# A change to a kernel

A Trainium2 kernel in raw Bass. Each change is traced through the code before it is run; then its result is given, and at the end why.

## The inputs

From the reference program:

~~~python
kernel_name = 'mk_seq_postln_d1_jaxref_r4_5794e5'
~~~

The reference program's inputs, by name, type and shape:

~~~text
L0_attn_x: float32 [16, 512, 256]
L0_attn_w_in: float32 [768, 256]
L0_attn_w_out: float32 [256, 256]
L0_ffn_wf: float32 [256, 256]
L0_ffn_uf: float32 [256, 256]
L0_ffn_bf: float32 [256]
L0_ffn_wi: float32 [256, 256]
L0_ffn_ui: float32 [256, 256]
L0_ffn_bi: float32 [256]
L0_ffn_wc: float32 [256, 256]
L0_ffn_uc: float32 [256, 256]
L0_ffn_bc: float32 [256]
L0_ffn_wo: float32 [256, 256]
L0_ffn_uo: float32 [256, 256]
L0_ffn_bo: float32 [256]
L0_ffn_in_c: float32 [256]
~~~

## The kernel

This version passes the check below. Parts that the changes do not touch are left out, as marked.

~~~python
import numpy as np
import concourse.bass as bass
from concourse import mybir
from contextlib import ExitStack
B, S, E = 16, 512, 256
H = 16
D = E // H
WIN = 128
NB = S // WIN
KC = E // 128
QUADS = H // 4
EPS = 1e-5
MASKED = -1e30
ROWS_Q = ((0, 0, 2), (2 * D, 0, 1))
ROWS_K = ((0, 0, 1), (D, 0, 2))
ROW_TILE = 3 * D
N_TILES = 8
ROW_BIAS = ROW_TILE + N_TILES
ROW_MAX = ROW_BIAS + 2
K_MAXIMA = ROW_MAX
K_SCORES = ROW_MAX + 1
PITCH = D + 1
VCOLS = H * PITCH + 16
STACK_DMAS = 8
PEELED = 6
MAXROW_DMAS = 2
def build(nc, x, xt, w_in, w_out, w_gates, u_gates, b_gates, w_o, u_o, b_o, in_c, pos_bias, tile_rows, out):
    F32, F32R, BF16 = mybir.dt.float32, mybir.dt.float32r, mybir.dt.bfloat16
    ACT, ALU, AX = mybir.ActivationFunctionType, mybir.AluOpType, mybir.AxisListType
    ctx = ExitStack()
    with ctx:
        def sb(name, shape, dt=F32):
            return ctx.enter_context(nc.sbuf_tensor(name, shape, dt))
        def sem(name):
            return ctx.enter_context(nc.semaphore(name))
# ... lines 36 to 41 left out
        Qs = sb("Qs", [128, H // 2, S], F32R)
        Ks = sb("Ks", [128, H // 2, S], F32R)
        qk_parts = sb("qk_parts", [128, 2, 2, 2, S], F32R)
        Vp = sb("Vp", [128, NB, VCOLS])
        Pt = sb("Pt", [128, 4, 2 * S])
        xt_raw = sb("xt_raw", [128, KC, S])
        xT = sb("xT", [128, 2, KC, S], F32R)
        max_q = sb("max_q", [128, 16])
# ... lines 50 to 70 left out
        bo_sb = sb("bo_sb", [128, E])
        minus_half = sb("minus_half", [128, NB])
        ident = sb("ident", [128, 128])
        ident_bf = sb("ident_bf", [128, 128], BF16)
        ident_r = sb("ident_r", [128, 128], F32R)
        mask = sb("mask", [128, 2, 2, 32], BF16)
        pos_raw = sb("pos_raw", [H, S])
        pos_parts = sb("pos_parts", [H, 2, S], F32R)
        tiles_raw = sb("tiles_raw", [N_TILES, 2, S])
        tiles_r = sb("tiles_r", [N_TILES, 2, S], F32R)
        banks = [ctx.enter_context(nc.psum_tensor(f"bank{i}", [128, S], F32)) for i in range(8)]
        MX, SC, CTX = banks[0:2], banks[2:4], banks[4]
        X, Y, Z = banks[5:8]
# ... lines 84 to 89 left out
        x1_dram = nc.dram_tensor("x1_dram", [B, S, E], F32).ap()
        parts_dram = nc.dram_tensor("parts_dram", [2, 2, H // 2, 2, D, S], F32).ap()
        tok = "(n p) e -> p n e"
        win_in, weights_in, small_in, pos_in = sem("win_in"), sem("weights_in"), sem("small_in"), sem("pos_in")
# ... lines 94 to 97 left out
        posrow = sem("posrow")
        out_sem = [sem(f"out{i}") for i in range(4)]
        const_ready, const_step, mem_ready, v_ones, w_hi, w_lo, c_init = (
            sem(n) for n in ("const_ready", "const_step", "mem_ready", "v_ones", "w_hi", "w_lo", "c_init"))
        pos_split, pos_hi, c0_hi, c0_lo = sem("pos_split"), sem("pos_hi"), sem("c0_hi"), sem("c0_lo")
        waits_passed = sem("waits_passed")
        bias_ready = sem("bias_ready")
        mx_ready, sc_ready, mt_ready, pv_ready, ct_ready, v_ready, qk_ready, ot_ready, op_ready, xt_ready, f_ready = (
            sem(n) for n in ("mx_ready", "sc_ready", "mt_ready", "pv_ready", "ct_ready", "v_ready", "qk_ready",
                             "ot_ready", "op_ready", "xt_ready", "f_ready"))
        exp_done, ctx_done, maxrow_done, v_done, qkhi_done, othi_done, x1hi_done, gate_done, chi_done, xhi_done = (
            sem(n) for n in ("exp_done", "ctx_done", "maxrow_done", "v_done", "qkhi_done", "othi_done", "x1hi_done",
                             "gate_done", "chi_done", "xhi_done"))
        red_done, rden_done, o_done, qklo_done, otlo_done, y_done, stat_done, mv_done, x1_done = (
            sem(n) for n in ("red_done", "rden_done", "o_done", "qklo_done", "otlo_done", "y_done",
                             "stat_done", "mv_done", "x1_done"))
# ... lines 114 to 121 left out
        STAGED = ((Win, w_stage[:, 0:1536]), (Wout, w_stage[:, 1536:2048]), (Wg, w_stage[:, 2048:3584]),
                  (Wo, w_stage[:, 3584:4096]), (Ug, gate[:, :, :].rearrange("p a b -> p (a b)")), (Uo, ctx_raw[:, :]))
        own_wait = (nc.gpsimd.engine, nc.sync.engine)
        def real(t):
            return not isinstance(t, int) or 0 <= t < B
        def wait(eng, s, per, t, k):
            if isinstance(t, int):
                if t < 0:
                    return
                k, t = (per, B - 1) if t >= B else (k, t)
                if per * t + k <= 0:
                    return
            eng.wait_ge(s, per * t + k)
            if not isinstance(t, int) and eng.engine in own_wait:
                stand_alone(eng)
        def stand_alone(eng):
            eng.sem_inc(waits_passed, 1)
        def before(t, g):
            return (t, g - 1) if g else (t - 1, QUADS - 1)
        def freed(eng, t, *users):
            for s, per, dt, k in (users if isinstance(t, int) else users[:1]):
                wait(eng, s, per, t + dt, k)
        LAST_GATES = (*MX, *SC, CTX)
        def gate_bank(t, k, bank):
            return LAST_GATES[k] if isinstance(t, int) and t == B - 1 and k < len(LAST_GATES) else bank
        def head(g, hh):
            h = 4 * g + hh
            return 64 * (h % 2), h // 2
        def steps(eng, step, last=B):
            for t in range(PEELED):
                step(t, t // 4, t % 4)
            rounds = (last - PEELED) // 4
            with eng.Fori(0, rounds) as r:
                for i in range(PEELED, PEELED + 4):
                    step(4 * r + i, r + i // 4, i % 4)
            for t in range(4 * rounds + PEELED, B):
                step(t, t // 4, t % 4)
        @block.sync
        def _(sp):
            v = "(c p) n -> p c n"
            sp.dma_start(xt_raw[:, :, :], xt[0].rearrange("(c p) s -> p c s", p=128)).then_inc(xt_in, 16)
            sp.dma_start(w_stage[:, 0:1536].rearrange("p (c n) -> p c n", c=KC), w_in.rearrange(v, p=128)).then_inc(win_in, 16)
            sp.dma_start(pos_raw[:, :], pos_bias).then_inc(pos_in, 16)
            sp.dma_start(tiles_raw[:, :, :], tile_rows).then_inc(pos_in, 16)
            sp.dma_start(bias_raw[:, :, :], b_gates).then_inc(small_in, 16)
            sp.dma_start(inc_sb[:, :], in_c).then_inc(small_in, 16)
            sp.dma_start(bo_sb[:, :], b_o).then_inc(small_in, 16)
            sp.dma_start(w_stage[:, 1536:2048].rearrange("p (c n) -> p c n", c=KC), w_out.rearrange(v, p=128)).then_inc(weights_in, 16)
            sp.dma_start(w_stage[:, 2048:3584].rearrange("p (c n) -> p c n", c=KC), w_gates.rearrange(v, p=128)).then_inc(weights_in, 16)
            sp.dma_start(w_stage[:, 3584:4096].rearrange("p (c n) -> p c n", c=KC), w_o.rearrange(v, p=128)).then_inc(weights_in, 16)
            sp.dma_start(gate[:, :, :].rearrange("p a b -> p (a b)").rearrange("p (c n) -> p c n", c=KC),
                         u_gates.rearrange(v, p=128)).then_inc(weights_in, 16)
            sp.dma_start(ctx_raw[:, :].rearrange("p (c n) -> p c n", c=KC), u_o.rearrange(v, p=128)).then_inc(weights_in, 16)
            def constant_rows():
                sp.wait_ge(pos_split, 2)
                for par in range(2):
                    r = 64 * par + ROW_TILE
                    for which, dst in enumerate((Qs, Ks)):
                        sp.dma_start(dst[r:r + N_TILES, :, :].bitcast(F32),
                                     tiles_r[:, which, :].bitcast(F32).unsqueeze(1).to_broadcast([N_TILES, H // 2, S])).then_inc(posrow, 16)
                    for part in range(2):
                        r = 64 * par + ROW_BIAS + part
                        sp.dma_start(Ks[r:r + 1, :, :].bitcast(F32),
                                     pos_parts[H // 2 * par:H // 2 * (par + 1), part, :].bitcast(F32)).then_inc(posrow, 16)
            def parts_to_dram(t, c):
                wait(sp, stacked[c], 16 * STACK_DMAS, t - 1, 16 * STACK_DMAS)
                for which in range(2):
                    wait(sp, qklo_done, 4, t, 2 * c + which + 1)
                    for part in range(2):
                        sp.dma_start(parts_dram[c, which, :, part, :, :],
                                     qk_parts[:, c, which, part, :].bitcast(F32)).then_inc(parts_out[c][which], 16)
            def stack(t, c):
                wait(sp, sc_ready, 32, t - 1, 16 * c + 16)
                for which in range(2):
                    wait(sp, parts_out[c][which], 32, t, 32)
                for which, (dst, groups) in enumerate(((Qs, ROWS_Q), (Ks, ROWS_K))):
                    src = parts_dram[c, which].rearrange("(b o) l d s -> o (l d) b s", o=2)
                    for odd in range(2):
                        for r, part, n in groups:
                            sp.dma_start(dst[64 * odd + r:64 * odd + r + n * D, 4 * c:4 * c + 4, :].bitcast(F32),
                                         src[odd, part * D:(part + n) * D, :, :]).then_inc(stacked[c], 16)
            def max_to_stack(t, g):
                wait(sp, maxrow_done, 4, t, g + 1)
                for odd in range(2):
                    r = 64 * odd + ROW_MAX
                    sp.dma_start(Qs[r:r + 1, 2 * g:2 * g + 2, :].bitcast(F32),
                                 max_rows[8 * odd:8 * odd + 8, :].bitcast(F32)).then_inc(maxrow[g], 16)
            def iteration(t):
                if real(t + 1):
                    wait(sp, xlo_done, 2, t, 2)
                    sp.dma_start(xt_raw[:, :, :], xt[t + 1].rearrange("(c p) s -> p c s", p=128)).then_inc(xt_in, 16)
                if real(t - 1):
                    wait(sp, y_done, 2, t - 2, 2)
                    sp.dma_start(x_res[:, :, :], x[t - 1].rearrange(tok, p=128)).then_inc(xres_in, 16)
                if real(t):
                    max_to_stack(t, 0)
                    parts_to_dram(t, 1)
                    stack(t, 1)
                    max_to_stack(t, 1)
                if real(t - 1):
                    wait(sp, x1_done, 4, t - 1, 4)
                    sp.dma_start(x1_dram[t - 1].rearrange(tok, p=128), y[:, :, :]).then_inc(x1_out, 16)
                if real(t):
                    if real(t + 1):
                        parts_to_dram(t + 1, 0)
                    max_to_stack(t, 2)
                    if real(t + 1):
                        stack(t + 1, 0)
                    max_to_stack(t, 3)
# ... lines 231 to 243 left out
            def load(t, i):
                sp.dma_start(ring[i], x1_dram[t].rearrange(tok, p=128)).then_inc(x1_in[i], 16)
# ... lines 246 to 259 left out
        def _(pool):
            gp = nc.gpsimd
            gp.memset(Qs[:, :, :].bitcast(F32), 1.0).then_inc(mem_ready, 1)
            gp.memset(ident[:, :], 0.0).then_inc(const_step, 1)
            gp.memset(mask[:, :, :, :], 0.0).then_inc(const_step, 1)
            gp.memset(minus_half[:, :], -0.5).then_inc(const_step, 1)
            pool.wait_ge(const_step, 3)
            gp.affine_select(out=ident[:, :], in_=ident[:, :], compare_op=ALU.not_equal, fill=1.0, base=0,
                             pattern=[[-1, 128]], channel_multiplier=1).then_inc(const_step, 1)
            gp.memset(mask[:, 0, 0, :], MASKED).then_inc(const_step, 1)
            for m in range(4):
                own, prev = mask[32 * m:32 * m + 32, :, 1, :], mask[32 * m:32 * m + 32, 1, 0, :]
                pool.wait_ge(const_step, 5 + 2 * m)
                gp.affine_select(out=own, in_=own, compare_op=ALU.is_ge, fill=MASKED, base=0,
                                 pattern=[[0, 2], [-1, 32]], channel_multiplier=1).then_inc(const_step, 1)
                pool.wait_ge(const_step, 6 + 2 * m)
                gp.affine_select(out=prev, in_=prev, compare_op=ALU.is_ge, fill=MASKED, base=0,
                                 pattern=[[1, 32]], channel_multiplier=-1).then_inc(const_step, 1)
            pool.wait_ge(const_step, 13)
            gp.tensor_copy(ident_bf[:, :], ident[:, :]).then_inc(const_ready, 1)
            gp.tensor_copy(ident_r[:, :], ident[:, :]).then_inc(const_ready, 1)
            gp.memset(Vp[:, :, :], 1.0).then_inc(v_ones, 1)
            def window(t, g, hh):
                p4 = Pt[:, hh, :].rearrange("p (j c) -> p j c", c=256)
                wait(pool, exp_done, 32, t, 8 * g + 2 * hh + 2)
                gp.affine_select(out=p4[:, :, 0:128], in_=p4[:, :, 0:128], compare_op=ALU.is_ge, fill=0.0, base=0,
                                 pattern=[[0, 4], [1, 128]], channel_multiplier=-1)
                gp.affine_select(out=p4[:, 0:3, 128:256], in_=p4[:, 0:3, 128:256], compare_op=ALU.is_ge, fill=0.0, base=0,
                                 pattern=[[0, 3], [-1, 128]], channel_multiplier=1).then_inc(masked_done, 1)
            def inverse_std(t):
                wait(pool, mv_done, 4, t, 4)
                gp.tensor_scalar(var_eps[:, :], mean_var[:, 0, :, 1], EPS, None, ALU.add).then_inc(vareps_done, 1)
                wait(pool, vareps_done, 1, t, 1)
                wait(pool, x1_done, 4, t - 1, 4)
                gp.tensor_tensor(rstd[:, 0, :], var_eps[:, :], minus_half[:, :], ALU.pow).then_inc(rstd_done, 1)
            def iteration(t):
                for g in range(QUADS):
                    pt, pg = before(t, g)
                    if real(pt):
                        for hh in range(4):
                            window(pt, pg, hh)
                    if g == 1 and real(t - 1):
                        inverse_std(t - 1)
# ... lines 303 to 327 left out
        def _(act):
            sc = nc.scalar
            def weights_hi(n):
                dst, src = STAGED[n]
                sc.activation(dst[:, 0, :, :].rearrange("p a b -> p (a b)"), src, ACT.Copy).then_inc(w_hi, 1)
            def x_hi(t, c):
                if c == 0:
                    wait(act, xt_in, 16, t, 16)
                    wait(act, v_ready, 2, t - 1, 2)
                sc.activation(xT[:, 0, c, :], xt_raw[:, c, :], ACT.Copy).then_inc(xhi_done, 1)
            def qk_hi(t, k, bank):
                wait(act, parts_out[k // 2][k % 2], 32, t - 1, 32)
                wait(act, qk_ready, 4, t, k + 1)
                sc.activation(qk_parts[:, k // 2, k % 2, 0, :], bank[:, :], ACT.Copy,
                              scale=float(D) ** -0.5 if k % 2 == 0 else 1.0).then_inc(qkhi_done, 1)
            def v_out(t, half, bank):
                if half == 0:
                    wait(act, pv_ready, 4, t - 1, 4)
                wait(act, v_ready, 2, t, half + 1)
                sc.activation(Vp[:, 2 * half:2 * half + 2, 0:H * PITCH].rearrange("p n (h d) -> p n h d", d=PITCH)[:, :, :, 0:D],
                              bank[:, :].rearrange("p (n h d) -> p n h d", n=2, h=H), ACT.Copy).then_inc(v_done, 1)
            def exps(t, g, hh):
                if hh == 0:
                    wait(act, pv_ready, 4, t, g)
                for a, n in enumerate((S, S - WIN)):
                    wait(act, sc_ready, 32, t, 8 * g + 2 * hh + a + 1)
                    sc.activation(Pt[:, hh, S * a:S * a + n], SC[a][:, 0:n], ACT.Exp).then_inc(exp_done, 1)
            def max_row(t, g):
                pt, pg = before(t, g)
                wait(act, maxrow[pg], 16 * MAXROW_DMAS, pt, 16 * MAXROW_DMAS)
                wait(act, mt_ready, 4, t, g + 1)
                sc.activation(max_rows[:, :], CTX[0:16, 0:128], ACT.Copy, scale=-1.0).then_inc(maxrow_done, 1)
            def ctx_out(t, g):
                wait(act, pv_ready, 4, t, g + 1)
                wait(act, ct_ready, 4, t, g)
                sc.activation(ctx_raw[:, :], CTX[:, :], ACT.Copy).then_inc(ctx_done, 1)
            def ot_hi(t, c, bank):
                if c == 0:
                    wait(act, op_ready, 2, t - 1, 2)
                wait(act, ot_ready, 2, t, c + 1)
                sc.activation(oT[:, 0, c, :], bank[:, :], ACT.Copy).then_inc(othi_done, 1)
            def x1_hi(t, c, bank):
                if c == 0:
                    wait(act, f_ready, 6, t - 1, 6)
                wait(act, xt_ready, 2, t, c + 1)
                sc.activation(x1T[:, 0, c, :], bank[:, :], ACT.Copy).then_inc(x1hi_done, 1)
# ... lines 374 to 383 left out
            def c_hi(t):
                wait(act, f_ready, 6, t, 6)
                for j in range(KC):
                    wait(act, c_done, 2, t, j + 1)
                    sc.activation(cT[:, 0, j, :], c2[:, j, :], ACT.Copy, scale=0.5).then_inc(chi_done, 1)
            def iteration(t):
                p1, p2, n1, now = real(t - 1), real(t - 2), real(t + 1), real(t)
                if p1: exps(t - 1, 3, 0)
                if p2: gates(t - 2, 4, Y)
                if p1: exps(t - 1, 3, 1)
                if p2: gates(t - 2, 5, Z)
                if p1: exps(t - 1, 3, 2)
                if now: qk_hi(t, 2, X)
                if p1: exps(t - 1, 3, 3)
                if now: max_row(t, 0)
                if now: qk_hi(t, 3, Y)
                if p1: ctx_out(t - 1, 3)
                if p2: c_hi(t - 2)
                if now: exps(t, 0, 0)
                if now: v_out(t, 0, X)
                if now: exps(t, 0, 1)
                if p1:
                    ot_hi(t - 1, 0, Z)
                    ot_hi(t - 1, 1, X)
                if now: exps(t, 0, 2)
                if now: v_out(t, 1, Y)
                if n1: x_hi(t + 1, 0)
                if now: exps(t, 0, 3)
                if n1: x_hi(t + 1, 1)
                if now: max_row(t, 1)
                if now: ctx_out(t, 0)
                if now: exps(t, 1, 0)
                if now: exps(t, 1, 1)
                if n1: qk_hi(t + 1, 0, Z)
                if now: exps(t, 1, 2)
                if p1:
                    x1_hi(t - 1, 0, Y)
                    x1_hi(t - 1, 1, Z)
                if now: exps(t, 1, 3)
                if n1: qk_hi(t + 1, 1, X)
                if now: max_row(t, 2)
                if p1: gates(t - 1, 0, Y)
                if now: ctx_out(t, 1)
                if now: exps(t, 2, 0)
                if now: exps(t, 2, 1)
                if p1: gates(t - 1, 1, X)
                if now: exps(t, 2, 2)
                if p1: gates(t - 1, 2, Y)
                if now: exps(t, 2, 3)
                if now: max_row(t, 3)
                if now: ctx_out(t, 2)
                if p1: gates(t - 1, 3, X)
# ... lines 436 to 450 left out
                x_hi(0, c)
            act.wait_ge(win_in, 16)
            weights_hi(0)
            act.wait_ge(pos_in, 32)
            sc.activation(tiles_r[:, :, :], tiles_raw[:, :, :], ACT.Copy).then_inc(pos_split, 1)
            sc.activation(pos_parts[:, 0, :], pos_raw[:, :], ACT.Copy).then_inc(pos_hi, 1)
            qk_hi(0, 0, Z)
            qk_hi(0, 1, X)
# ... lines 459 to 463 left out
            for j in range(KC):
                sc.activation(cT[:, 0, j, :], c2[:, j, :], ACT.Copy, scale=0.5).then_inc(c0_hi, 1)
            act.wait_ge(v_ones, 1)
            act.wait_ge(w_lo, 6)
# ... lines 468 to 474 left out
            def hi2(t, i):
                if not isinstance(t, int) or t >= 2:
                    act.wait_ge(o2_ready, 2 * t - 2)
                for c in range(KC):
                    act.wait_ge(t2_ready, 2 * t + (c + 1))
                    sc.activation(parts2[i][:, 0, c, :], banks[2 * i + c][:, :], ACT.Copy).then_inc(t2hi, 1)
# ... lines 481 to 490 left out
            def layernorm2(t, i):
                act.wait_ge(sh2, t + 1)
                z = z_ring[i % 4]
                for n in range(NB):
                    sc.activation(z[:, n, :], z[:, n, :], ACT.Identity, bias=shift[:, i % 2, n:n + 1],
                                  scale=rstd[:, i % 2, n:n + 1]).then_inc(fin2, 1)
# ... lines 497 to 504 left out
        def _(dve):
            ve = nc.vector
            def minus_hi(out_, in_, hi, scale=1.0):
                return ve.scalar_tensor_tensor(out_, in_, scale, hi.bitcast(F32), op0=ALU.mult, op1=ALU.subtract)
            def weights_lo(n):
                dst, src = STAGED[n]
                dve.wait_ge(w_hi, n + 1)
                minus_hi(dst[:, 1, :, :].rearrange("p a b -> p (a b)"), src,
                         dst[:, 0, :, :].rearrange("p a b -> p (a b)")).then_inc(w_lo, 1)
            def x_lo(t, c):
                wait(dve, xhi_done, 2, t, c + 1)
                minus_hi(xT[:, 1, c, :], xt_raw[:, c, :], xT[:, 0, c, :]).then_inc(xlo_done, 1)
            def qk_lo(t, k, bank):
                wait(dve, qkhi_done, 4, t, k + 1)
                minus_hi(qk_parts[:, k // 2, k % 2, 1, :], bank[:, :], qk_parts[:, k // 2, k % 2, 0, :],
                         float(D) ** -0.5 if k % 2 == 0 else 1.0).then_inc(qklo_done, 1)
            def maxima(t, g, hh):
                if hh == 0:
                    wait(dve, mt_ready, 4, t, g)
                for a in range(2):
                    wait(dve, mx_ready, 32, t, 8 * g + 2 * hh + a + 1)
                    at = 8 * (hh % 2) + 4 * (hh // 2) + 2 * a
                    ve.tensor_reduce(out=max_q[:, at:at + 2],
                                     in_=MX[a][:, :].rearrange("p (n k) -> p n k", n=2), axis=AX.X, op=ALU.max).then_inc(red_done, 1)
            def normalise(t, g, bank):
                c4 = bank[:, :].rearrange("p (n h d) -> p n h d", n=NB, h=4)
                wait(dve, ct_ready, 4, t, g + 1)
                wait(dve, o_done, 4, t, g)
                ve.reciprocal(rden[:, :].rearrange("p (n h) -> p n h", n=NB), c4[:, :, :, D]).then_inc(rden_done, 1)
                wait(dve, rden_done, 4, t, g + 1)
                wait(dve, ot_ready, 2, t - 1, 2)
                o4 = o_tok[:, :, 4 * D * g:4 * D * (g + 1)].rearrange("p n (h d) -> p n h d", h=4)
                r4 = rden[:, :].rearrange("p (n h) -> p n h", n=NB).unsqueeze(3).to_broadcast([128, NB, 4, D])
                ve.tensor_tensor(o4, c4[:, :, :, 0:D], r4, ALU.mult).then_inc(o_done, 1)
            def ot_lo(t, c, bank):
                wait(dve, othi_done, 2, t, c + 1)
                minus_hi(oT[:, 1, c, :], bank[:, :], oT[:, 0, c, :]).then_inc(otlo_done, 1)
# ... lines 542 to 557 left out
            def layernorm(t):
                wait(dve, rstd_done, 1, t, 1)
                for n in range(NB):
                    ve.tensor_scalar(y[:, n, :], y[:, n, :], mean_var[:, 0, n, 0:1], rstd[:, 0, n:n + 1],
                                     ALU.subtract, ALU.mult).then_inc(x1_done, 1)
            def x1_lo(t, c, bank):
                wait(dve, x1hi_done, 2, t, c + 1)
                minus_hi(x1T[:, 1, c, :], bank[:, :], x1T[:, 0, c, :]).then_inc(x1lo_done, 1)
# ... lines 566 to 574 left out
            def c_lo(t):
                for j in range(KC):
                    wait(dve, chi_done, 2, t, j + 1)
                    minus_hi(cT[:, 1, j, :], c2[:, j, :], cT[:, 0, j, :], 0.5).then_inc(clo_done, 1)
            def iteration(t):
                p1, p2, n1, now = real(t - 1), real(t - 2), real(t + 1), real(t)
                if now:
                    for hh in range(4):
                        maxima(t, 0, hh)
                if p1: normalise(t - 1, 2, Z)
                if now: qk_lo(t, 2, X)
                if p2: update(t - 2, 1)
                if now: qk_lo(t, 3, Y)
                if now: maxima(t, 1, 0)
                if p1: normalise(t - 1, 3, Z)
                if p2: c_lo(t - 2)
                if now: maxima(t, 1, 1)
                if p1:
                    ot_lo(t - 1, 0, Z)
                    ot_lo(t - 1, 1, X)
                if now: maxima(t, 1, 2)
                if now: maxima(t, 1, 3)
                if n1: x_lo(t + 1, 0)
                if p1: residual(t - 1, 0, Z)
                if n1: x_lo(t + 1, 1)
                if p1: residual(t - 1, 1, X)
                if p1: statistics(t - 1)
                if now: maxima(t, 2, 0)
                if now: normalise(t, 0, Y)
                if now: maxima(t, 2, 1)
                if p1: layernorm(t - 1)
                if n1: qk_lo(t + 1, 0, Z)
                if now: maxima(t, 2, 2)
                if p1:
                    x1_lo(t - 1, 0, Y)
                    x1_lo(t - 1, 1, Z)
                if now: maxima(t, 2, 3)
                if n1: qk_lo(t + 1, 1, X)
                if now:
                    for hh in range(4):
                        maxima(t, 3, hh)
                    normalise(t, 1, Z)
                if p1: update(t - 1, 0)
# ... lines 618 to 659 left out
            def lo2(t, i):
                for c in range(KC):
                    dve.wait_ge(t2hi, 2 * t + (c + 1))
                    minus_hi(parts2[i][:, 1, c, :], banks[2 * i + c][:, :], parts2[i][:, 0, c, :]).then_inc(t2lo, 1)
            def finish(t, rnd, i):
# ... lines 665 to 676 left out
                for n in range(NB):
                    dve.wait_ge(st2, 4 * t + (n + 1))
                    stand_alone(dve)
                    ve.bn_aggr(mean_var[:, i % 2, n, :], stats[:, n, :]).then_inc(mv2, 1)
            lo2(0, 0)
            lo2(1, 1)
            for a in range(2):
                dve.wait_ge(cu_ready, a + 1)
                ve.tensor_tensor(x_hidden[:, a, :].rearrange("p (n e) -> p n e", n=2), banks[6 + a][:, :].rearrange("p (n e) -> p n e", n=2),
                                 bo_sb[:, :].unsqueeze(1).to_broadcast([128, 2, E]), ALU.add).then_inc(cu_sum, 1)
            for a in range(2):
                dve.wait_ge(cuhi_done, a + 1)
# ... lines 689 to 691 left out
        @block.tensor
        def _(pe):
            te = nc.tensor
            TOGETHER = ((0, 0), (0, 1), (0, 2), (1, 0), (1, 1), (2, 2), (3, 2))
            PASSES = ((0, 0), (0, 1), (1, 0))
            def product(out_, pairs, s, first=True, last=True):
                todo = [(w(a), m(b)) for w, m in pairs for a, b in PASSES]
                for n, (w, m) in enumerate(todo):
                    ins = te.matmul(out_, w, m, start=(first and n == 0), stop=(last and n == len(todo) - 1))
                if s is not None:
                    ins.then_inc(s, 1)
            def masked_scores(t, g, hh):
                base, blk = head(g, hh)
                if hh == 0:
                    wait(pe, stacked[g // 2], 16 * STACK_DMAS, t, 16 * STACK_DMAS)
                q, k = Qs[base:base + K_MAXIMA, blk, :], Ks[base:base + K_MAXIMA, blk, :]
                for halves in ((0, 1),) if (g, hh) in TOGETHER else ((0,), (1,)):
                    for a in halves:
                        wait(pe, red_done, 32, t, 8 * g + 2 * hh + a - 1)
                        for n in (2 * a, 2 * a + 1):
                            keys = k[:, (n - 1) * WIN:(n + 1) * WIN] if n else k[:, 0:WIN].unsqueeze(1).to_broadcast([K_MAXIMA, 2, WIN])
                            te.matmul(MX[a][:, 256 * (n % 2):256 * (n % 2) + 256], q[:, n * WIN:(n + 1) * WIN], keys,
                                      start=(n % 2 == 0), stop=False, skip_group_check=True)
                    for a in halves:
                        for m in range(4):
                            cut = MX[a][32 * m:32 * m + 32, :].rearrange("p (n c) -> p n c", n=4)[:, :, 32 * m:32 * m + 32]
                            edge = mask[:, :, :, :].rearrange("p n b c -> p (n b) c") if a == 0 else \
                                mask[:, 1, :, :].unsqueeze(1).to_broadcast([128, 2, 2, 32])
                            ins = te.matmul(cut, ident_bf[:, 32 * m:32 * m + 32], edge, start=False, stop=True, skip_group_check=True)
                        ins.then_inc(mx_ready, 1)
            def max_transpose(t, g):
                wait(pe, red_done, 32, t, 8 * g + 8)
                wait(pe, ctx_done, 4, t, g - 1)
                te.transpose(CTX[0:16, 0:128], max_q[:, :], ident[:, :]).then_inc(mt_ready, 1)
            def scores(t, g, hh):
                base, blk = head(g, hh)
                if hh == 0:
                    wait(pe, maxrow[g], 16 * MAXROW_DMAS, t, 16 * MAXROW_DMAS)
                q, k = Qs[base:base + K_SCORES, blk, :], Ks[base:base + K_SCORES, blk, :]
                for a in range(2):
                    wait(pe, exp_done, 32, t, 8 * g + 2 * hh + a - 1)
                    for j in (2 * a, 2 * a + 1):
                        width = min(2 * WIN, S - j * WIN)
                        ins = te.matmul(SC[a][:, 256 * (j % 2):256 * (j % 2) + width], k[:, j * WIN:(j + 1) * WIN],
                                        q[:, j * WIN:j * WIN + width], start=True, stop=True)
                    ins.then_inc(sc_ready, 1)
            def values(t, g, slot_t):
                wait(pe, masked_done, 16, t, 4 * g + 4)
                if g == 0:
                    wait(pe, v_done, 2, t, 2)
                nt, ng = (t, g + 1) if g < 3 else (slot_t, 0)
                if real(nt):
                    wait(pe, maxrow_done, 4, nt, ng + 1)
                else:
                    wait(pe, ctx_done, 4, t, g)
                for j in range(NB):
                    width = min(2 * WIN, S - j * WIN)
                    for hh in range(4):
                        h = 4 * g + hh
                        ins = te.matmul(CTX[32 * hh:32 * hh + 32, j * WIN:j * WIN + width], Vp[:, j, PITCH * h:PITCH * h + 32],
                                        Pt[:, hh, 256 * j:256 * j + width], start=(j == 0), stop=(j == NB - 1),
                                        skip_group_check=True)
                ins.then_inc(pv_ready, 1)
            def ctx_transpose(t, g, bank):
                wait(pe, ctx_done, 4, t, g + 1)
                for n in range(NB):
                    ins = te.transpose(bank[:, WIN * n:WIN * (n + 1)], ctx_raw[:, WIN * n:WIN * (n + 1)], ident[:, :])
                ins.then_inc(ct_ready, 1)
            def project_qk(t, k, bank):
                wait(pe, xlo_done, 2, t, 2)
                col = E * (k % 2) + 128 * (k // 2)
                product(bank[:, :], [(lambda a, c=c: Win[:, a, c, col:col + 128], lambda b, c=c: xT[:, b, c, :])
                                     for c in range(KC)], qk_ready)
            def project_v(t, half, bank):
                for n in (2 * half, 2 * half + 1):
                    product(bank[:, E * (n % 2):E * (n % 2) + E],
                            [(lambda a, c=c: xT[:, a, c, n * WIN:(n + 1) * WIN], lambda b, c=c: Win[:, b, c, 2 * E:3 * E])
                             for c in range(KC)], v_ready if n % 2 else None)
            def o_transpose(t, c, bank):
                wait(pe, o_done, 4, t, 4)
                for n in range(NB):
                    ins = te.transpose(bank[:, WIN * n:WIN * (n + 1)], o_tok[:, n, 128 * c:128 * c + 128], ident[:, :])
                ins.then_inc(ot_ready, 1)
            def project_out(t, half, bank):
                wait(pe, otlo_done, 2, t, 2)
                for n in (2 * half, 2 * half + 1):
                    product(bank[:, E * (n % 2):E * (n % 2) + E],
                            [(lambda a, c=c: oT[:, a, c, n * WIN:(n + 1) * WIN], lambda b, c=c: Wout[:, b, c, :])
                             for c in range(KC)], op_ready if n % 2 else None)
            def x1_transpose(t, c, bank):
                wait(pe, x1_done, 4, t, 4)
                for n in range(NB):
                    ins = te.transpose(bank[:, WIN * n:WIN * (n + 1)], y[:, n, 128 * c:128 * c + 128], ident[:, :])
                ins.then_inc(xt_ready, 1)
            def gate_pairs(k, weight, operand):
                col = E * (k % 3) + 128 * (k // 3)
                return [(lambda a, c=c: weight[:, a, c, col:col + 128], lambda b, c=c: operand[:, b, c, :]) for c in range(KC)]
            def last_gates_of_state(gates_of):
                pe.wait_ge(clo_done, 2 * (B - 1))
                pe.wait_ge(red_done, 32 * B)
                pe.wait_ge(exp_done, 32 * B)
                pe.wait_ge(ctx_done, 4 * B)
                for k in gates_of:
                    product(LAST_GATES[k][:, :], gate_pairs(k, Ug, cT), None, last=False)
            def gate_product(t, k, bank):
                if k == 0:
                    wait(pe, x1lo_done, 2, t, 2)
                    wait(pe, clo_done, 2, t - 1, 2)
                if gate_bank(t, k, bank) is bank:
                    product(bank[:, :], gate_pairs(k, Ug, cT) + gate_pairs(k, Wg, x1T), f_ready)
                else:
                    product(gate_bank(t, k, bank)[:, :], gate_pairs(k, Wg, x1T), f_ready, first=False)
            def iteration(t):
                p1, p2, n1, now = real(t - 1), real(t - 2), real(t + 1), real(t)
                def attend(g, hh):
                    pt, pg = before(t, g)
                    if now:
                        masked_scores(t, g, hh)
                    if real(pt):
                        scores(pt, pg, hh)
                attend(0, 0)
                if p2:
                    freed(pe, t, (gate_done, 6, -2, 3), (gate_done, 6, -2, 1), (x1lo_done, 2, -2, 1))
# ... lines 815 to 931 left out
                last_gates_of_state((3, 4))
                for k in range(4):
                    gate_product(t, k, None)
            pe.wait_ge(const_ready, 2)
            pe.wait_ge(w_lo, 1)
            project_qk(0, 0, Z)
            project_qk(0, 1, X)
            pe.wait_ge(posrow, 16 * 8)
            iteration(0)
            pe.wait_ge(w_lo, 6)
            pe.wait_ge(c0_lo, 2)
# ... lines 943 to 988 left out
def kernel(L0_attn_x, L0_attn_w_in, L0_attn_w_out, L0_ffn_wf, L0_ffn_uf, L0_ffn_bf, L0_ffn_wi, L0_ffn_ui, L0_ffn_bi,
           L0_ffn_wc, L0_ffn_uc, L0_ffn_bc, L0_ffn_wo, L0_ffn_uo, L0_ffn_bo, L0_ffn_in_c):
    import concourse.bacc as bacc
    from concourse.bass_utils import run_bass_kernel_spmd
    def rows(a):
        return np.ascontiguousarray(a)
    slopes = np.exp2(-(np.arange(H, dtype=np.float32) + 1.0) * 8.0 / H).astype(np.float32)
    positions = np.arange(S, dtype=np.float32) - S // 2
    tile = np.arange(S) // 32
    behind = (tile[None, :] - np.arange(N_TILES)[:, None]) % N_TILES
    left_out = np.where(behind > 4, np.float32(MASKED), np.float32(0))
    in_tile = (tile[None, :] % N_TILES == np.arange(N_TILES)[:, None]).astype(np.float32)
    tile_rows = np.ascontiguousarray(np.stack([left_out, in_tile], axis=1).astype(np.float32))
    arrays = {
        "x": rows(L0_attn_x),
        "xt": rows(np.transpose(L0_attn_x, (0, 2, 1))),
# ... lines 1005 to 1011 left out
        "b_o": rows(np.broadcast_to(np.reshape(L0_ffn_bo, (1, E)), (128, E))),
        "in_c": rows(np.transpose(np.reshape(L0_ffn_in_c, (KC, 128)))),
        "pos_bias": -np.concatenate([slopes[0::2], slopes[1::2]])[:, None] * positions[None, :],
        "tile_rows": tile_rows,
    }
    nc = bacc.Bacc("TRN2", target_bir_lowering=False, num_devices=1)
    args = [nc.dram_tensor(f"in_{n}", a.shape, mybir.dt.from_np(a.dtype), kind="ExternalInput").ap() for n, a in arrays.items()]
    result = nc.dram_tensor("result", (B, S, E), mybir.dt.float32, kind="ExternalOutput").ap()
# ... lines 1020 to 1023 left out
~~~

## The check

Each version is built for the chip and then run in the instruction-level simulator with its race detector on. The run must end, and the outputs must be finite and agree with the reference within bounds. A version can fail by a data race, a semaphore race, a deadlock, NaN or inf, wrong values, a read of memory that it has not written, or a refusal by the build. The simulator fills memory that was never written with NaN and refuses most reads of bytes that still belong to an earlier tile. The race detector takes semaphore waits and drains, with what follows from them, as order. Queue order serves between TensorE's matmuls and transposes, except in the row-tile case below; on another engine it does not order a compute instruction's write after an earlier compute instruction's read, whatever the distance. It also counts as data races, when nothing orders them, two engines on one PSUM bank and 32-partition quadrant, reads included; two matmuls from different row tiles of one tiling mode into one bank and quadrant; and two Pool instructions in which different Q7 cores both read or both write the same 16 partitions, the cores being counted from each operand's start partition. A wait on an engine's compute instruction covers its earlier compute instructions. Most reads of SBUF or PSUM bytes last written under another tensor's name are refused, padding included.

## Change 1, to the kernel above

~~~diff
--- before.py
+++ after.py
@@ -13,9 +13,7 @@
 MASKED = -1e30
 ROWS_Q = ((0, 0, 2), (2 * D, 0, 1))
 ROWS_K = ((0, 0, 1), (D, 0, 2))
-ROW_TILE = 3 * D
-N_TILES = 8
-ROW_BIAS = ROW_TILE + N_TILES
+ROW_BIAS = 3 * D
 ROW_MAX = ROW_BIAS + 2
 K_MAXIMA = ROW_MAX
 K_SCORES = ROW_MAX + 1
@@ -24,7 +22,8 @@
 STACK_DMAS = 8
 PEELED = 6
 MAXROW_DMAS = 2
-def build(nc, x, xt, w_in, w_out, w_gates, u_gates, b_gates, w_o, u_o, b_o, in_c, pos_bias, tile_rows, out):
+POSROW_DMAS = 4
+def build(nc, x, xt, w_in, w_out, w_gates, u_gates, b_gates, w_o, u_o, b_o, in_c, pos_bias, out):
     F32, F32R, BF16 = mybir.dt.float32, mybir.dt.float32r, mybir.dt.bfloat16
     ACT, ALU, AX = mybir.ActivationFunctionType, mybir.AluOpType, mybir.AxisListType
     ctx = ExitStack()
@@ -71,13 +70,10 @@
         bo_sb = sb("bo_sb", [128, E])
         minus_half = sb("minus_half", [128, NB])
         ident = sb("ident", [128, 128])
-        ident_bf = sb("ident_bf", [128, 128], BF16)
         ident_r = sb("ident_r", [128, 128], F32R)
-        mask = sb("mask", [128, 2, 2, 32], BF16)
+        mask = sb("mask", [128, 2 * WIN])
         pos_raw = sb("pos_raw", [H, S])
         pos_parts = sb("pos_parts", [H, 2, S], F32R)
-        tiles_raw = sb("tiles_raw", [N_TILES, 2, S])
-        tiles_r = sb("tiles_r", [N_TILES, 2, S], F32R)
         banks = [ctx.enter_context(nc.psum_tensor(f"bank{i}", [128, S], F32)) for i in range(8)]
         MX, SC, CTX = banks[0:2], banks[2:4], banks[4]
         X, Y, Z = banks[5:8]
@@ -144,9 +140,8 @@
         LAST_GATES = (*MX, *SC, CTX)
         def gate_bank(t, k, bank):
             return LAST_GATES[k] if isinstance(t, int) and t == B - 1 and k < len(LAST_GATES) else bank
-        def head(g, hh):
-            h = 4 * g + hh
-            return 64 * (h % 2), h // 2
+        def pair_half(s):
+            return s // 2, s % 2
         def steps(eng, step, last=B):
             for t in range(PEELED):
                 step(t, t // 4, t % 4)
@@ -162,7 +157,6 @@
             sp.dma_start(xt_raw[:, :, :], xt[0].rearrange("(c p) s -> p c s", p=128)).then_inc(xt_in, 16)
             sp.dma_start(w_stage[:, 0:1536].rearrange("p (c n) -> p c n", c=KC), w_in.rearrange(v, p=128)).then_inc(win_in, 16)
             sp.dma_start(pos_raw[:, :], pos_bias).then_inc(pos_in, 16)
-            sp.dma_start(tiles_raw[:, :, :], tile_rows).then_inc(pos_in, 16)
             sp.dma_start(bias_raw[:, :, :], b_gates).then_inc(small_in, 16)
             sp.dma_start(inc_sb[:, :], in_c).then_inc(small_in, 16)
             sp.dma_start(bo_sb[:, :], b_o).then_inc(small_in, 16)
@@ -173,12 +167,8 @@
                          u_gates.rearrange(v, p=128)).then_inc(weights_in, 16)
             sp.dma_start(ctx_raw[:, :].rearrange("p (c n) -> p c n", c=KC), u_o.rearrange(v, p=128)).then_inc(weights_in, 16)
             def constant_rows():
-                sp.wait_ge(pos_split, 2)
+                sp.wait_ge(pos_split, 1)
                 for par in range(2):
-                    r = 64 * par + ROW_TILE
-                    for which, dst in enumerate((Qs, Ks)):
-                        sp.dma_start(dst[r:r + N_TILES, :, :].bitcast(F32),
-                                     tiles_r[:, which, :].bitcast(F32).unsqueeze(1).to_broadcast([N_TILES, H // 2, S])).then_inc(posrow, 16)
                     for part in range(2):
                         r = 64 * par + ROW_BIAS + part
                         sp.dma_start(Ks[r:r + 1, :, :].bitcast(F32),
@@ -261,27 +251,22 @@
             gp = nc.gpsimd
             gp.memset(Qs[:, :, :].bitcast(F32), 1.0).then_inc(mem_ready, 1)
             gp.memset(ident[:, :], 0.0).then_inc(const_step, 1)
-            gp.memset(mask[:, :, :, :], 0.0).then_inc(const_step, 1)
+            gp.memset(mask[:, :], 0.0).then_inc(const_step, 1)
             gp.memset(minus_half[:, :], -0.5).then_inc(const_step, 1)
             pool.wait_ge(const_step, 3)
             gp.affine_select(out=ident[:, :], in_=ident[:, :], compare_op=ALU.not_equal, fill=1.0, base=0,
                              pattern=[[-1, 128]], channel_multiplier=1).then_inc(const_step, 1)
-            gp.memset(mask[:, 0, 0, :], MASKED).then_inc(const_step, 1)
-            for m in range(4):
-                own, prev = mask[32 * m:32 * m + 32, :, 1, :], mask[32 * m:32 * m + 32, 1, 0, :]
-                pool.wait_ge(const_step, 5 + 2 * m)
-                gp.affine_select(out=own, in_=own, compare_op=ALU.is_ge, fill=MASKED, base=0,
-                                 pattern=[[0, 2], [-1, 32]], channel_multiplier=1).then_inc(const_step, 1)
-                pool.wait_ge(const_step, 6 + 2 * m)
-                gp.affine_select(out=prev, in_=prev, compare_op=ALU.is_ge, fill=MASKED, base=0,
-                                 pattern=[[1, 32]], channel_multiplier=-1).then_inc(const_step, 1)
-            pool.wait_ge(const_step, 13)
-            gp.tensor_copy(ident_bf[:, :], ident[:, :]).then_inc(const_ready, 1)
+            own, prev = mask[:, WIN:2 * WIN], mask[:, 0:WIN]
+            gp.affine_select(out=own, in_=own, compare_op=ALU.is_ge, fill=MASKED, base=0,
+                             pattern=[[-1, WIN]], channel_multiplier=1).then_inc(const_ready, 1)
+            gp.affine_select(out=prev, in_=prev, compare_op=ALU.is_ge, fill=MASKED, base=0,
+                             pattern=[[1, WIN]], channel_multiplier=-1).then_inc(const_ready, 1)
+            pool.wait_ge(const_step, 4)
             gp.tensor_copy(ident_r[:, :], ident[:, :]).then_inc(const_ready, 1)
             gp.memset(Vp[:, :, :], 1.0).then_inc(v_ones, 1)
             def window(t, g, hh):
                 p4 = Pt[:, hh, :].rearrange("p (j c) -> p j c", c=256)
-                wait(pool, exp_done, 32, t, 8 * g + 2 * hh + 2)
+                wait(pool, exp_done, 32, t, 8 * g + 4 * (hh // 2) + 3 + hh % 2)
                 gp.affine_select(out=p4[:, :, 0:128], in_=p4[:, :, 0:128], compare_op=ALU.is_ge, fill=0.0, base=0,
                                  pattern=[[0, 4], [1, 128]], channel_multiplier=-1)
                 gp.affine_select(out=p4[:, 0:3, 128:256], in_=p4[:, 0:3, 128:256], compare_op=ALU.is_ge, fill=0.0, base=0,
@@ -346,12 +331,14 @@
                 wait(act, v_ready, 2, t, half + 1)
                 sc.activation(Vp[:, 2 * half:2 * half + 2, 0:H * PITCH].rearrange("p n (h d) -> p n h d", d=PITCH)[:, :, :, 0:D],
                               bank[:, :].rearrange("p (n h d) -> p n h d", n=2, h=H), ACT.Copy).then_inc(v_done, 1)
-            def exps(t, g, hh):
-                if hh == 0:
+            def exps(t, g, s):
+                pair, a = pair_half(s)
+                n = S - WIN * a
+                if s == 0:
                     wait(act, pv_ready, 4, t, g)
-                for a, n in enumerate((S, S - WIN)):
-                    wait(act, sc_ready, 32, t, 8 * g + 2 * hh + a + 1)
-                    sc.activation(Pt[:, hh, S * a:S * a + n], SC[a][:, 0:n], ACT.Exp).then_inc(exp_done, 1)
+                for odd in range(2):
+                    wait(act, sc_ready, 32, t, 8 * g + 2 * s + odd + 1)
+                    sc.activation(Pt[:, 2 * pair + odd, S * a:S * a + n], SC[odd][:, 0:n], ACT.Exp).then_inc(exp_done, 1)
             def max_row(t, g):
                 pt, pg = before(t, g)
                 wait(act, maxrow[pg], 16 * MAXROW_DMAS, pt, 16 * MAXROW_DMAS)
@@ -451,8 +438,7 @@
                 x_hi(0, c)
             act.wait_ge(win_in, 16)
             weights_hi(0)
-            act.wait_ge(pos_in, 32)
-            sc.activation(tiles_r[:, :, :], tiles_raw[:, :, :], ACT.Copy).then_inc(pos_split, 1)
+            act.wait_ge(pos_in, 16)
             sc.activation(pos_parts[:, 0, :], pos_raw[:, :], ACT.Copy).then_inc(pos_hi, 1)
             qk_hi(0, 0, Z)
             qk_hi(0, 1, X)
@@ -518,14 +504,20 @@
                 wait(dve, qkhi_done, 4, t, k + 1)
                 minus_hi(qk_parts[:, k // 2, k % 2, 1, :], bank[:, :], qk_parts[:, k // 2, k % 2, 0, :],
                          float(D) ** -0.5 if k % 2 == 0 else 1.0).then_inc(qklo_done, 1)
-            def maxima(t, g, hh):
-                if hh == 0:
+            def maxima(t, g, s):
+                pair, a = pair_half(s)
+                if s == 0:
                     wait(dve, mt_ready, 4, t, g)
-                for a in range(2):
-                    wait(dve, mx_ready, 32, t, 8 * g + 2 * hh + a + 1)
-                    at = 8 * (hh % 2) + 4 * (hh // 2) + 2 * a
-                    ve.tensor_reduce(out=max_q[:, at:at + 2],
-                                     in_=MX[a][:, :].rearrange("p (n k) -> p n k", n=2), axis=AX.X, op=ALU.max).then_inc(red_done, 1)
+                for odd in range(2):
+                    wait(dve, mx_ready, 32, t, 8 * g + 2 * s + odd + 1)
+                    if not isinstance(t, int):
+                        stand_alone(dve)
+                    for n in (2 * a, 2 * a + 1):
+                        at, keys = 8 * odd + 4 * pair + n, slice(0 if n else WIN, 2 * WIN)
+                        raw = MX[odd][:, 256 * (n % 2):256 * (n % 2) + 256][:, keys]
+                        ins = ve.tensor_tensor_reduce(out=raw, in0=raw, in1=mask[:, keys], scale=1.0, scalar=MASKED,
+                                                      op0=ALU.add, op1=ALU.max, accum_out=max_q[:, at:at + 1])
+                    ins.then_inc(red_done, 1)
             def normalise(t, g, bank):
                 c4 = bank[:, :].rearrange("p (n h d) -> p n h d", n=NB, h=4)
                 wait(dve, ct_ready, 4, t, g + 1)
@@ -692,7 +684,6 @@
         @block.tensor
         def _(pe):
             te = nc.tensor
-            TOGETHER = ((0, 0), (0, 1), (0, 2), (1, 0), (1, 1), (2, 2), (3, 2))
             PASSES = ((0, 0), (0, 1), (1, 0))
             def product(out_, pairs, s, first=True, last=True):
                 todo = [(w(a), m(b)) for w, m in pairs for a, b in PASSES]
@@ -700,41 +691,40 @@
                     ins = te.matmul(out_, w, m, start=(first and n == 0), stop=(last and n == len(todo) - 1))
                 if s is not None:
                     ins.then_inc(s, 1)
-            def masked_scores(t, g, hh):
-                base, blk = head(g, hh)
-                if hh == 0:
+            def raw_scores(t, g, s):
+                pair, a = pair_half(s)
+                if s == 0:
                     wait(pe, stacked[g // 2], 16 * STACK_DMAS, t, 16 * STACK_DMAS)
-                q, k = Qs[base:base + K_MAXIMA, blk, :], Ks[base:base + K_MAXIMA, blk, :]
-                for halves in ((0, 1),) if (g, hh) in TOGETHER else ((0,), (1,)):
-                    for a in halves:
-                        wait(pe, red_done, 32, t, 8 * g + 2 * hh + a - 1)
-                        for n in (2 * a, 2 * a + 1):
-                            keys = k[:, (n - 1) * WIN:(n + 1) * WIN] if n else k[:, 0:WIN].unsqueeze(1).to_broadcast([K_MAXIMA, 2, WIN])
-                            te.matmul(MX[a][:, 256 * (n % 2):256 * (n % 2) + 256], q[:, n * WIN:(n + 1) * WIN], keys,
-                                      start=(n % 2 == 0), stop=False, skip_group_check=True)
-                    for a in halves:
-                        for m in range(4):
-                            cut = MX[a][32 * m:32 * m + 32, :].rearrange("p (n c) -> p n c", n=4)[:, :, 32 * m:32 * m + 32]
-                            edge = mask[:, :, :, :].rearrange("p n b c -> p (n b) c") if a == 0 else \
-                                mask[:, 1, :, :].unsqueeze(1).to_broadcast([128, 2, 2, 32])
-                            ins = te.matmul(cut, ident_bf[:, 32 * m:32 * m + 32], edge, start=False, stop=True, skip_group_check=True)
-                        ins.then_inc(mx_ready, 1)
+                for n in (2 * a, 2 * a + 1):
+                    keys = slice(0 if n else WIN, 2 * WIN)
+                    for odd in range(2):
+                        if n == 2 * a:
+                            wait(pe, red_done, 32, t, 8 * g + 2 * s + odd - 1)
+                        rows = slice(64 * odd, 64 * odd + K_MAXIMA)
+                        first = (n - 1) * WIN + keys.start
+                        ins = te.matmul(MX[odd][:, 256 * (n % 2):256 * (n % 2) + 256][:, keys],
+                                        Qs[rows, 2 * g + pair, n * WIN:(n + 1) * WIN], Ks[rows, 2 * g + pair, first:(n + 1) * WIN],
+                                        start=True, stop=True)
+                        if n % 2:
+                            ins.then_inc(mx_ready, 1)
             def max_transpose(t, g):
                 wait(pe, red_done, 32, t, 8 * g + 8)
                 wait(pe, ctx_done, 4, t, g - 1)
                 te.transpose(CTX[0:16, 0:128], max_q[:, :], ident[:, :]).then_inc(mt_ready, 1)
-            def scores(t, g, hh):
-                base, blk = head(g, hh)
-                if hh == 0:
+            def scores(t, g, s):
+                pair, a = pair_half(s)
+                if s == 0:
                     wait(pe, maxrow[g], 16 * MAXROW_DMAS, t, 16 * MAXROW_DMAS)
-                q, k = Qs[base:base + K_SCORES, blk, :], Ks[base:base + K_SCORES, blk, :]
-                for a in range(2):
-                    wait(pe, exp_done, 32, t, 8 * g + 2 * hh + a - 1)
-                    for j in (2 * a, 2 * a + 1):
-                        width = min(2 * WIN, S - j * WIN)
-                        ins = te.matmul(SC[a][:, 256 * (j % 2):256 * (j % 2) + width], k[:, j * WIN:(j + 1) * WIN],
-                                        q[:, j * WIN:j * WIN + width], start=True, stop=True)
-                    ins.then_inc(sc_ready, 1)
+                for j in (2 * a, 2 * a + 1):
+                    width = min(2 * WIN, S - j * WIN)
+                    for odd in range(2):
+                        if j == 2 * a:
+                            wait(pe, exp_done, 32, t, 8 * g + 2 * s + odd - 1)
+                        rows = slice(64 * odd, 64 * odd + K_SCORES)
+                        ins = te.matmul(SC[odd][:, 256 * (j % 2):256 * (j % 2) + width], Ks[rows, 2 * g + pair, j * WIN:(j + 1) * WIN],
+                                        Qs[rows, 2 * g + pair, j * WIN:j * WIN + width], start=True, stop=True)
+                        if j % 2:
+                            ins.then_inc(sc_ready, 1)
             def values(t, g, slot_t):
                 wait(pe, masked_done, 16, t, 4 * g + 4)
                 if g == 0:
@@ -803,12 +793,12 @@
                     product(gate_bank(t, k, bank)[:, :], gate_pairs(k, Wg, x1T), f_ready, first=False)
             def iteration(t):
                 p1, p2, n1, now = real(t - 1), real(t - 2), real(t + 1), real(t)
-                def attend(g, hh):
+                def attend(g, s):
                     pt, pg = before(t, g)
                     if now:
-                        masked_scores(t, g, hh)
+                        raw_scores(t, g, s)
                     if real(pt):
-                        scores(pt, pg, hh)
+                        scores(pt, pg, s)
                 attend(0, 0)
                 if p2:
                     freed(pe, t, (gate_done, 6, -2, 3), (gate_done, 6, -2, 1), (x1lo_done, 2, -2, 1))
@@ -932,11 +922,11 @@
                 last_gates_of_state((3, 4))
                 for k in range(4):
                     gate_product(t, k, None)
-            pe.wait_ge(const_ready, 2)
+            pe.wait_ge(const_ready, 3)
             pe.wait_ge(w_lo, 1)
             project_qk(0, 0, Z)
             project_qk(0, 1, X)
-            pe.wait_ge(posrow, 16 * 8)
+            pe.wait_ge(posrow, 16 * POSROW_DMAS)
             iteration(0)
             pe.wait_ge(w_lo, 6)
             pe.wait_ge(c0_lo, 2)
@@ -994,11 +984,6 @@
         return np.ascontiguousarray(a)
     slopes = np.exp2(-(np.arange(H, dtype=np.float32) + 1.0) * 8.0 / H).astype(np.float32)
     positions = np.arange(S, dtype=np.float32) - S // 2
-    tile = np.arange(S) // 32
-    behind = (tile[None, :] - np.arange(N_TILES)[:, None]) % N_TILES
-    left_out = np.where(behind > 4, np.float32(MASKED), np.float32(0))
-    in_tile = (tile[None, :] % N_TILES == np.arange(N_TILES)[:, None]).astype(np.float32)
-    tile_rows = np.ascontiguousarray(np.stack([left_out, in_tile], axis=1).astype(np.float32))
     arrays = {
         "x": rows(L0_attn_x),
         "xt": rows(np.transpose(L0_attn_x, (0, 2, 1))),
@@ -1012,7 +997,6 @@
         "b_o": rows(np.broadcast_to(np.reshape(L0_ffn_bo, (1, E)), (128, E))),
         "in_c": rows(np.transpose(np.reshape(L0_ffn_in_c, (KC, 128)))),
         "pos_bias": -np.concatenate([slopes[0::2], slopes[1::2]])[:, None] * positions[None, :],
-        "tile_rows": tile_rows,
     }
     nc = bacc.Bacc("TRN2", target_bir_lowering=False, num_devices=1)
     args = [nc.dram_tensor(f"in_{n}", a.shape, mybir.dt.from_np(a.dtype), kind="ExternalInput").ap() for n, a in arrays.items()]
~~~

### Trace

1. Hunks in order.
   - Constants: `ROW_BIAS` 56 to 48, `ROW_MAX` 58 to 50, `K_MAXIMA` 50, `K_SCORES` 51. `POSROW_DMAS` is 4. `build` loses `tile_rows`.
   - Buffers: `ident_bf`, `tiles_raw` and `tiles_r` go. `mask` becomes fp32 `[128, 256]`.
   - `head` becomes `pair_half`.
   - sync: the tile DMAs go, `pos_split` wait 2 to 1.
   - Pool: new mask construction, `const_ready` gets three increments, new `exp_done` count in `window`.
   - ACT: `exps` by (pair, a) with both parities; `pos_in` 32 to 16; the tile copy goes.
   - DVE: `maxima` uses `tensor_tensor_reduce` in place on MX, with `mask` and `max_q`.
   - PE: `raw_scores` and `scores` interleave the parities over banks MX[odd] and SC[odd]; `const_ready` 3, `posrow` 64.
   - Host: `tile_rows` leaves the dict.

2. Setup counts. `pos_in` now has one DMA, 16 = 16. The passing code waited for `pos_split` 2 with one ACT increment shown, so one remains from unseen lines, and that meets 1. `constant_rows` issues 2 x 2 = 4 DMAs, 64 = `16 * POSROW_DMAS`. The argument lists shrink together. These close; the unseen part of `kernel` is not guessed at.

3. Is `mask` built before it is read? `pool.wait_ge(const_step, 3)` covers the three memsets. `own` (columns 128:256) and `prev` (0:128) are disjoint and all operands start at partition 0, so the Q7 cores keep to their own partitions. Each select and the `ident_r` copy increments `const_ready`, and the copy waits for `const_step` 4, the `ident` select. PE passes `pe.wait_ge(const_ready, 3)` before `iteration(0)`; DVE then waits on `mx_ready`. The chain is closed.

4. Mask meaning. `own` keeps p - i >= 0, a key not after the query. `prev` keeps i - p >= 0, distance 128 + p - i <= 128. `window` uses the same limits: for `p4[:, 0:3, 128:256]` it keeps p - i >= 0, distance 128 + i - p <= 128. The maxima are over exactly the window.

5. Stacked rows. Qs rows 48 and 49 keep `gp.memset(Qs..., 1.0)`, while Ks rows 48, 49, 112 and 113 get the position parts. Row 50 holds minus the maximum in Qs, and Ks there relies on an initialisation in left-out lines. Data rows end at 47, so nothing overlaps.

6. `raw_scores`, t=0, g=0, s=0: pair 0, a 0. n=0 writes MX[odd] columns 128:256 from keys 0:128; n=1 writes 256:512 from keys 0:256. Columns 0:128 are not read, since `keys` for n=0 is 128:256 too. For s=1, n=2 and 3 fill 512 columns. The odd=0 wait is `red_done` 8g+2s-1 = 1, the read of MX[0] at s=0; odd=1 waits for 2. A middle trip g=2, s=2 waits for 19 and 20; the last, s=3 and g=3, for 29 and 30. All agree.

7. Do two row tiles share a bank? Odd 0 uses partitions 0:50 and MX[0], SC[0]; odd 1 uses 64:114 and MX[1], SC[1]. The banks differ, so the PSUM rule on different row tiles is kept. The `mx_ready` increments come from alternating row tiles, and the Trainium skill's TensorE page says that matmuls start and end in program order, so counts 1 and 2 stand for odd 0 and odd 1.

8. `maxima`. One input is PSUM and the other SBUF, and the output is fp32 PSUM, which VectorE may write with a 4-byte dtype. The four columns per (odd, pair) are `8 * odd + 4 * pair + n`: 0..15, the old layout. The two reduces of a half touch different columns of MX and `max_q`. The first write of a group waits for `mt_ready`. Eight increments per g meet `max_transpose`'s 8g+8. Closed for order; the builder's treatment of `tensor_tensor_reduce` is not printed.

9. `exps` and `window`. Exp order in a pair: s even odd0, odd1, then s odd odd0, odd1. Head hh = 2*pair+odd is complete at 4*pair+3+odd, the new wait: hh=0 at 3, 1 at 4, 2 at 7, 3 at 8. `scores` waits for `exp_done` 8g+2s+odd-1, the previous read of SC[odd]. For a=1, widths 256 and 128 give 384 columns, the n of `exps`. The counts close.

10. Does a removed row leave a value unprotected? The tile rows were inside `K_SCORES` too: `behind > 4` added -1e30 to scores five to seven 32-tiles back (and to future tiles). Now the exponential sees every key j against queries in blocks j and j+1, out to distance 255, before `window` replaces anything.

11. Size of those scores. `pos_bias` is `-slopes * positions` on the key, so older keys score higher. `slopes[0]` = 2^-0.5 = 0.7071. The subtracted maximum covers distance at most 128. A key at p=0 against i=127 stands 127 positions beyond the oldest window key, a bias excess of 127 x 0.7071 = 89.8. Fp32 exp overflows above about 88.72. Formerly distances reached at most 159, an excess of 31 x 0.7071 = 21.9. Future keys have falling bias and are harmless.

12. Could q·k pull it below the limit? The excess is 89.8 plus the far key's product, less the gain of the window maximum over the distance-128 bias. With small products it stays near 89.8. With products of order one it is about 89 with a spread of order one, over 16 sequences and three block pairs. Some element very likely passes 88.72, so `sc.activation(Pt[...], SC[odd][:, 0:n], ACT.Exp)` writes inf at head 0.

13. Does the inf reach the output? `affine_select(... fill=0.0)` selects rather than multiplies, so `values` reads 0 there, and the final numbers would be sound. The inf is therefore on the way only. The check names finite outputs, and its NaN-or-inf failure may also cover values written midway.

14. Weighing. Order, counts, banks and operands close in steps 2 to 9. The remaining fault is the overflow in `Pt` at head 0, met at the first group of sequence 0 or soon after, on any schedule. The forecast is an inf on the way; a pass remains quite possible if only outputs are examined, since `window` erases every such element.

Verdict before the run: it produces NaN or inf (chance of passing: 46 in 100).

### Result

The version produced NaN or inf.

~~~text
NonfiniteError: dt.float32@bank2_set:[[512, 128], [1, 512]]_acted has 6 nonfinite elements, 0.0091552734375%
~~~

## Trying a fix

Steps 10 to 12 found it: `bank2` is `SC[0]`, and 512 columns mean `a` = 0 in `exps`. The exponential overflows at 6 of 128 x 512 elements, 0.00916 percent. The subtracted maximum needs headroom; the window entries of `mask` can supply it for every query.

~~~diff
--- before.py
+++ after.py
@@ -252,5 +252,5 @@
             gp.memset(Qs[:, :, :].bitcast(F32), 1.0).then_inc(mem_ready, 1)
             gp.memset(ident[:, :], 0.0).then_inc(const_step, 1)
-            gp.memset(mask[:, :], 0.0).then_inc(const_step, 1)
+            gp.memset(mask[:, :], 32.0).then_inc(const_step, 1)
             gp.memset(minus_half[:, :], -0.5).then_inc(const_step, 1)
             pool.wait_ge(const_step, 3)
~~~

Every windowed maximum rises by 32, so the exponent of step 11 falls from 89.8 to about 58, with room for the products. The factor exp(-32) stands in both numerator and the ones column of `Vp`, and `normalise` divides it out. Fp32 holds 1.3e-14 and its reciprocal. No count or buffer changes. The remaining risks are a use of `mask` or `max_q` in left-out lines, and a second fault that the early stop hid. Chance of passing: 85 in 100.

The patched version passed the check.

The pass confirms that a lower exponent ends the overflow, and that no second fault in what the check covers lay behind it; it does not show how much of the 32 was needed, and the patched version was not run on a chip. The patch cures the fault and keeps the change whole. It gives up range at the small end: scores more than about 55 below the window maximum now leave fp32's normal range.

## Why change 1 failed

The rule that decides is that the check refuses a nonfinite activation result, even one that a later select erases; the message shows it. By the code, `window` replaces these elements with 0.0 before `values`, so on a chip the result would likely be unharmed (not run).

Before the change the tile rows protected these lines: -1e30 beyond four tiles held the excess to 21.9.

The trace in hindsight. The forecast was right, and by the real cause: steps 10 and 11 decided it, with 255, 127 x 0.7071 = 89.8, 159 and 21.9 all recounting correctly. Distances 255 and 254 (89.1) give 1 + 2 elements per block, six in two blocks, which matches the reported count and makes head 0 likely; the message does not print which elements they were.

Step 7 is false in a number: "Odd 0 uses partitions 0:50 and MX[0], SC[0]" holds for MX only; `K_SCORES` is 51, so SC uses 0:51, and odd 1 uses 64:115 there. The bank argument stands.

The first result settles step 12's doubt about the products and step 13's about values midway. The wait counts of steps 6, 8 and 9 recount, and the patched version passed with them unchanged.

Step 2's remaining `pos_split` increment and step 5's Ks row rested on left-out lines.

To carry over. When a masking term is removed from scores because a later select zeroes the same elements, compute the largest exponent of the elements outside the window against the subtracted maximum, and compare it with 88.72 in fp32.
